# A change to a kernel

A Trainium2 kernel in raw Bass. Each change is traced through the code before it is run; then its result is given, and at the end why.

## The inputs

The reference program's inputs, by name, type and shape:

~~~text
x: float32 [16, 512, 128]
adj: float32 [512, 512]
L0_gnn_alpha_train: float32 [512]
L0_gnn_w: float32 [128, 128]
L0_gnn_d: float32 [128]
L0_gnn_fc_in_w: float32 [128, 128]
L0_gnn_fc_in_b: float32 [128]
L1_gnn_node_vec1: float32 [512, 10]
L1_gnn_node_vec2: float32 [10, 512]
L1_gnn_W: float32 [896, 128]
L1_gnn_b: float32 [128]
~~~

## The kernel

This version passes the check below. Parts that the changes do not touch are left out, as marked.

~~~python
import concourse.bass as bass
from concourse import mybir
from contextlib import ExitStack
from math import comb
def graph_resnorm_kernel(nc, x, xT, adjP, adjT, alpha, alphaB, wT, dvec, fcw, bin_, nv1T, nv2, W, bout, out):
    F32 = mybir.dt.float32
    F32R = mybir.dt.float32r
    ALU = mybir.AluOpType
    ACT = mybir.ActivationFunctionType
    AX = mybir.AxisListType
    P = nc.NUM_PARTITIONS
    B, N, D = x.shape
    NT = N // P
    GB = 4
    SIZES = (2, 4, 4, 4, 2)
    G = len(SIZES)
# ... lines 17 to 23 left out
    NP5 = 5
    PW = 3 * D
    NV = 4
    MIX = 3
    STAT = 2
    NORM1 = 3
    NORM2 = 4
# ... lines 31 to 33 left out
    with ctx:
# ... lines 35 to 38 left out
        def sem(name):
            return ctx.enter_context(nc.semaphore(name))
        def f32(ap):
            return ap.bitcast(F32)
# ... lines 43 to 46 left out
        WC = [sb(f"WP_{part}", [P, NP5 * D], F32R) for part in ("hi", "lo")]
        wp = sb("wp", [P, NP5, D])
# ... lines 49 to 51 left out
        bias_c = sb("bias_c", [P, D])
        bmean = sb("bmean", [P, 1])
        g_bias = sb("g_bias", [P, NT, D])
        s1 = sb("s1", [P, NT])
        gs1 = sb("gs1", [P, NT])
        s2 = sb("s2", [P, NT])
        a1 = sb("a1", [P, NT])
        a2 = sb("a2", [P, NT])
# ... lines 60 to 62 left out
        yT = [[sb(f"y{i}T_{part}", [P, 2, N], F32R) for part in ("hi", "lo")] for i in range(I3)]
        Z0 = sb("Z0", [P, NT, GB, D])
        Z1 = sb("Z1", [P, NT, GB, D])
# ... lines 66 to 69 left out
        sq = hs[:, 2:4, :, :]
        hT = [sb(f"hT_{part}", [P, 2, GB, D], F32R) for part in ("hi", "lo")]
        late = sb("late", [P, 4, GB, D])
        res = late[:, 0:2, :, :]
        outb = late[:, 2:4, :, :]
        adapt = [sb(f"adapt{i}", [P, 2, 2, D]) for i in range(2)]
        ss = [sb(f"ss{l}", [P, NT, GB]) for l in (1, 2)]
        var = [sb(f"var{l}", [P, NT, GB]) for l in (1, 2)]
        root = [sb(f"root{l}", [P, NT, GB]) for l in (1, 2)]
        inv = [sb(f"inv{l}", [P, NT, GB]) for l in (1, 2)]
        quo = [sb(f"quo{l}", [P, NT, GB]) for l in (1, 2)]
        sd = [sb(f"sd{l}", [P, NT, GB]) for l in (1, 2)]
        r2 = sb("r2", [P, NT, GB])
# ... lines 83 to 97 left out
        RF = sb("RF", [P, I3, J3, D])
        bias_sd = RF[:, 0, 0:2, :]
# ... lines 100 to 123 left out
        left = [pb(f"left{i}", [P, 512]) for i in range(2)]
        right_pair = pb("right_pair", [P, 2, 512])
        right = [right_pair[:, i, :] for i in range(2)]
        turn = pb("turn", [P, 512])
# ... lines 128 to 131 left out
        adj_loaded = [sem(f"adj_loaded{t}") for t in range(NT)]
        adjT_loaded = [sem(f"adjT_loaded{t}") for t in range(NT)]
        w_loaded, d_loaded, fcw_loaded, b_loaded = map(
            sem, ("w_loaded", "d_loaded", "fcw_loaded", "b_loaded"))
        alpha_loaded, row_loaded, nv_loaded, wp_loaded, bout_loaded = map(
            sem, ("alpha_loaded", "row_loaded", "nv_loaded", "wp_loaded", "bout_loaded"))
        idle_set = sem("idle_set")
        ident_step, gate_exp, gate_step, row_exp, row_ready, d_step = map(
            sem, ("ident_step", "gate_exp", "gate_step", "row_exp", "row_ready", "d_step"))
        at_ready, at_high, at_low, xd_low = map(
            sem, ("at_ready", "at_high", "at_low", "xd_low"))
        nv_zeroed, nv_high, nv_low, xts_scaled = map(
            sem, ("nv_zeroed", "nv_high", "nv_low", "xts_scaled"))
        a_scaled, a_ready, a_high, a_low = map(
            sem, ("a_scaled", "a_ready", "a_high", "a_low"))
        p_made, p_high, p_low = map(sem, ("p_made", "p_high", "p_low"))
        cp_made, cp_copied, fc_made, r_level, rc_high, rc_low = map(
            sem, ("cp_made", "cp_copied", "fc_made", "r_level", "rc_high", "rc_low"))
        binom_set = sem("binom_set")
        q_made, q_scaled, q_turned, q_copied = map(sem, ("q_made", "q_scaled", "q_turned", "q_copied"))
        v_init, v_step, v_made, v_rows, v_back, v_turned, v_copied, gb_made, gb_done = map(
            sem, ("v_init", "v_step", "v_made", "v_rows", "v_back", "v_turned", "v_copied", "gb_made",
                  "gb_done"))
        v_near, v_mid, h_full = map(sem, ("v_near", "v_mid", "h_full"))
        wp_step, wp_mean, wc_high, wc_low = map(sem, ("wp_step", "wp_mean", "wc_high", "wc_low"))
        z_made, relu_done, zmax_done, zneg_done, z_exp, zrec_done, a_done, coef_done, bias_step = map(
            sem, ("z_made", "relu_done", "zmax_done", "zneg_done", "z_exp", "zrec_done", "a_done", "coef_done",
                  "bias_step"))
        x_loaded = [sem(f"x_loaded{i}") for i in range(GB)]
        xt_loaded = [sem(f"xt_loaded{i}") for i in range(GB)]
        xs_high, xs_low, xts_high, xts_low = map(sem, ("xs_high", "xs_low", "xts_high", "xts_low"))
        left_made, left_drained, yT_high = map(sem, ("left_made", "left_drained", "yT_high"))
        right_made, right_copied, base_made, right_drained = map(
            sem, ("right_made", "right_copied", "base_made", "right_drained"))
# ... lines 166 to 178 stand in the diff
                 ("ATd", 1), ("AT", 0), ("C1@ACT",), ("ATd", 2), ("AT", 1), ("C2@ACT",), ("ATd", 3), ("AT", 2),
                 ("AT", 3), ("C34",), ("yf", 2), ("yf", 3), ("Rsum", 1), ("As", 0), ("yf", 4), ("Ah@POOL", 0),
                 ("splitx@POOL", 0), ("Ah@POOL", 1), ("y1@PE", 0), ("C58@PE",), ("splitxT@SP", 0), ("Ah@POOL", 2),
                 ("Ah@POOL", 3), ("splitxT@POOL", 0), ("splitx@ACT+DVE", 1), ("As@ACT", 1), ("Ah@ACT", 0),
                 ("y1@ACT+DVE", 0), ("As@DVE", 1), ("C58@ACT",), ("Ah@ACT", 1), ("Rsum", 2), ("Rsum", 3),
                 ("As@DVE", 2), ("Rsum", 4), ("Rsum", 5), ("y1@PE", 1), ("fc",), ("A2", 0), ("A2", 1), ("A2", 2),
                 ("A2", 3), ("As@DVE", 3), ("Rsum", 6), ("Rsum", 7), ("row",), ("y1@ACT+DVE", 1), ("As@ACT", 2),
                 ("As@ACT", 3), ("Ah@ACT", 2), ("Ah@ACT", 3), ("splitxT@POOL+SP", 1), ("splitx@SP", 0),
                 ("splitx@POOL", 1), ("A2e@ACT", 0), ("A2e@ACT", 1), ("RC@DVE",), ("A2e@DVE", 0), ("A2e@DVE", 1),
                 ("A2e", 2), ("A2e", 3), ("RC@ACT",), ("splitxT@ACT", 0), ("y2", 0), ("RClo",), ("A3", 0),
                 ("R@ACT+DVE", 0, 0), ("nv",), ("splitx@ACT+POOL", 2), ("splitxT@SP", 2), ("splitx@SP", 1),
                 ("splitx@SP", 2), ("R@ACT+DVE", 0, 1), ("splitxT@ACT", 1), ("splitx@DVE", 2), ("A3@PE+ACT", 1),
# ... lines 191 to 232 left out
                 ("ss1", 3, 0), ("nr2", 2, 2), ("sq1", 3, 1), ("out", 2, 2), ("ss1", 3, 1), ("sd1", 3, 0),
                 ("W", 3, 0, 0), ("O2", 3, 2), ("T", 3, 1), ("sd1", 3, 1), ("sq1", 3, 2), ("ss2", 2, 3), ("O2", 3, 3),
                 ("ss1", 3, 2), ("nr2", 2, 3), ("sq1", 3, 3), ("out", 2, 3), ("ss1", 3, 3), ("y1", 15),
                 ("W", 3, 0, 1), ("R", 14, 2), ("sq2", 3, 0), ("y2", 15), ("W", 3, 1, 0), ("T", 3, 2), ("R", 14, 3),
                 ("sd1", 3, 2), ("W", 3, 1, 1), ("ss2", 3, 0), ("sq2", 3, 1), ("R", 15, 0), ("R", 15, 1),
                 ("nr2", 3, 0), ("out@ACT+SP", 3, 0), ("ss2@DVE", 3, 1), ("out@DVE", 3, 0), ("W", 3, 2, 0),
                 ("ss2@ACT", 3, 1), ("out@SP", 3, 1), ("R@PE+DVE", 15, 2), ("sd1@DVE", 3, 3), ("T", 3, 3),
                 ("R@ACT", 15, 2), ("R", 15, 3), ("W", 3, 2, 1), ("nr2", 3, 1), ("sq2", 3, 2), ("out@ACT+DVE", 3, 1),
                 ("sd1@ACT", 3, 3), ("O1@PE+DVE", 4, 0), ("W@ACT+POOL", 3, 3, 0), ("O1@ACT+POOL", 4, 0), ("O1", 4, 1),
                 ("ss2", 3, 2), ("W@PE+DVE", 3, 3, 0), ("O1", 4, 2), ("nr2", 3, 2), ("O1", 4, 3), ("W", 3, 3, 1),
                 ("sq1", 4, 0), ("sq2", 3, 3), ("O2", 4, 0), ("O2", 4, 1), ("ss1@DVE", 4, 0), ("T", 4, 0),
                 ("ss1@ACT", 4, 0), ("sq1", 4, 1), ("out@SP", 3, 2), ("sd1@DVE", 4, 0), ("O2", 4, 2),
# ... lines 245 to 256 stand in the diff
                (stage, index) for (stage, _, only), index in mine
                if stage in names and (not only or "PE" in only.split("+")))}
# ... lines 259 to 264 stand in the diff
        def mix_set(g, u):
            return u % 2 if g == L else 0
        def mix_before(g, u, at):
            return at - 1 if g == L and u else at
        CP_READY = {p: 1 if p == 1 else 2 if p == 2 else 3 if p < 5 else 4 for p in range(1, STEPS)}
        def places_of(g, u):
# ... lines 271 to 283 stand in the diff
            return tile.rearrange("p b d -> p (b d)")
        def three(pe, bank, weights, moving, first, last):
            pe.matmul(bank, weights[0], moving[0], start=first, stop=False)
            pe.matmul(bank, weights[0], moving[1], start=False, stop=False)
            return pe.matmul(bank, weights[1], moving[0], start=False, stop=last)
        def split_done(engine, n):
            engine.wait_ge(xs_low if n >= 2 else xd_low, n - 1 if n >= 2 else n + 1)
        def run(engine, stages):
            for name, *index in ORDER:
                stage, _, only = name.partition("@")
                if stage in stages and (not only or engine in only.split("+")):
                    stages[stage](*index)
# ... lines 296 to 298 left out
        out_v = out.rearrange("b (p t) d -> p b t d", t=NT)
        @block.sync
        def _(sp):
            def load_x(n):
                if n >= GB:
                    split_done(sp, n - GB)
                sp.dma_start(x_in[:, n % GB, :], x_v[:, n:n + 1, :].squeeze(1)).then_inc(x_loaded[n % GB], 16)
            def load_xT(n):
                if n >= GB:
                    sp.wait_ge(xts_low, n - GB + 1)
                sp.dma_start(xt_in[:, n % GB, :], xT_v[:, n:n + 1, :].squeeze(1)).then_inc(xt_loaded[n % GB], 16)
            def load(t):
                sp.dma_start(AT[:, t, :], adjT[t:t + 1, :, :].squeeze(0)).then_inc(adjT_loaded[t], 16)
            load(0)
            sp.dma_start(alpha_in[:, :], alpha.rearrange("(p t) -> p t", t=NT)).then_inc(alpha_loaded, 16)
            sp.dma_start(dcol[:, 0:1], dvec.rearrange("(p a) -> p a", a=1)).then_inc(d_loaded, 16)
# ... lines 315 to 317 left out
            for t in range(NT):
                sp.dma_start(A[:, t, :], adjP[t:t + 1, :, :].squeeze(0)).then_inc(adj_loaded[t], 16)
            sp.dma_start(fcw_in[:, :], fcw).then_inc(fcw_loaded, 16)
            sp.dma_start(b_in[:, :], bin_.rearrange("(p a) -> p a", a=1)).then_inc(b_loaded, 16)
            sp.dma_start(gi_row[:, :], alphaB).then_inc(row_loaded, 16)
            load_xT(0)
            load_xT(1)
            sp.wait_ge(nv_zeroed, 2)
            for part in range(3):
                rows = slice(KS * part, KS * part + RANK)
                sp.dma_start(nv_in[0][rows, :], nv1T).then_inc(nv_loaded, 16)
                sp.dma_start(nv_in[1][rows, :], nv2).then_inc(nv_loaded, 16)
# ... lines 330 to 333 left out
            sp.dma_start(wp[:, 0:3, :], w_rows[:, 0:3, :]).then_inc(wp_loaded, 16)
            sp.wait_ge(cp_made, 1)
            sp.dma_start(wp_more[:, :, :], w_rows[:, 3:5, :]).then_inc(wp_loaded, 16)
            sp.dma_start(wp[:, 3:5, :], w_rows[:, 5:7, :]).then_inc(wp_loaded, 16)
            sp.dma_start(bias_in[:, :], bout).then_inc(bout_loaded, 16)
            def next_x(n):
                if n - 2 + GB < B and n >= 2:
                    load_x(n - 2 + GB)
            def next_xT(n):
                if n - 1 + GB < B and n >= 1:
# ... lines 344 to 363 stand in the diff
            act.dma_start(x_in[:, 0, :], x_v[:, 0:1, :].squeeze(1)).then_inc(x_loaded[0], 16)
            act.wait_ge(alpha_loaded, 16)
            nc.scalar.activation(esum[:, :, 0], alpha_in[:, :], ACT.Exp, scale=-1.0).then_inc(gate_exp, 1)
            def c1_copy():
                act.wait_ge(cp_made, 1)
                nc.scalar.activation(C1_SLOTS, turn[:, 0:2 * D].rearrange("p (k d) -> p k d", k=2),
                                     ACT.Copy).then_inc(cp_copied, 1)
            def c2_copy():
                act.wait_ge(cp_made, 2)
                nc.scalar.activation(C2_SLOTS, turn[:, 2 * D:4 * D].rearrange("p (k d) -> p k d", k=2),
                                     ACT.Copy).then_inc(cp_copied, 1)
            def c34_copy():
                act.wait_ge(cp_made, 3)
                nc.scalar.activation(CU[:, 2, :], turn[:, 2 * D:3 * D], ACT.Copy)
                nc.scalar.activation(CP[:, 3:5, :].rearrange("p k d -> p (k d)"), turn[:, 0:2 * D],
                                     ACT.Copy).then_inc(cp_copied, 1)
            def c58_copy():
                act.wait_ge(cp_made, 4)
                nc.scalar.activation(CP[:, 5:9, :].rearrange("p k d -> p (k d)"), tail[:, :],
                                     ACT.Copy).then_inc(cp_copied, 1)
            def at_split(t):
                act.wait_ge(at_ready, t + 1)
                nc.scalar.activation(TA[0][0][:, t, :], AT[:, t, :], ACT.Copy).then_inc(at_high, 1)
            def row_part():
                act.wait_ge(row_loaded, 16)
                nc.scalar.activation(gi_row[:, :], gi_row[:, :], ACT.Exp, scale=-1.0).then_inc(row_exp, 1)
            def nv_part():
                act.wait_ge(nv_loaded, 96)
                for i in range(2):
                    nc.scalar.activation(nv_s[i], nv_in[i], ACT.Copy).then_inc(nv_high, 1)
# ... lines 394 to 401 left out
            def power_high(k, mt, bank):
                act.wait_ge(p_made, NT * (k - 2) + mt + 1)
                nc.scalar.activation(TA[k - 1][0][:, mt, :], bank, ACT.Copy,
                                     scale=gcol[:, mt:mt + 1] if k == 3 else 1.0).then_inc(p_high, 1)
# ... lines 406 to 427 left out
            def split_x(n):
# ... lines 429 to 444 left out
            def inner(n, t):
                g, b = PLACE[n]
                act.wait_ge(right_made, NT * n + t + 1)
                if (g > 1 and b == 0 or g == 1 and b == FIRST_SLOT[0]) and t == 0:
                    act.wait_ge(left_drained, left_at[("O1", g - 1, NT - 1)] + 1)
# ... lines 450 to 452 left out
                nc.scalar.activation(Z1[:, t, b, :], bank[:, D:2 * D], ACT.Copy).then_inc(right_copied, 1)
            def outer1(g, t):
                act.wait_ge(left_drained, left_at[("O1", g, t)] + 1)
                if g:
                    act.wait_ge(left_made, left_at[("O2", g - 1, NT - 1)] + 1)
                z = slots_of(g)
                nc.scalar.activation(U[0][:, t, z.start * D:z.stop * D], flat(Z1[:, t, z, :]),
                                     ACT.Copy).then_inc(u_high, 1)
            def square1(g, u):
# ... lines 462 to 464 left out
                else:
                    act.wait_ge(left_drained, left_at[("O2", g, u)] + 1)
                nb = SIZES[g]
# ... lines 468 to 477 left out
                nc.scalar.activation(sq[:, 0, 0:nb, :], unit(h, g, u), ACT.Square).then_inc(sq1_done, 1)
            def root1(g, u):
                act.wait_ge(ss1_step, STAT * (NT * g + u + 1))
                nc.scalar.activation(root[0][:, u, 0:SIZES[g]], var[0][:, u, 0:SIZES[g]], ACT.Sqrt).then_inc(rt1_done, 1)
            def turned(g, u):
                q = NT * g + u
                act.wait_ge(turn_made, q + 1)
                if earlier(q) is not None:
# ... lines 486 to 505 stand in the diff
                    act.wait_ge(sd1_step, NORM1 * NT * G)
                    for b in range(SIZES[g]):
                        last = nc.scalar.activation(bias_sd[:, b, :], bias_c[:, :], ACT.Copy,
                                                    scale=sd[0][:, u, b:b + 1])
                    last.then_inc(bias_scaled, 1)
            def square2(g, u):
                q = NT * g + u
                nb = SIZES[g]
                if last_unit(g, u):
                    act.wait_ge(last_full, 1)
                else:
                    act.wait_ge(res_full, w_at[("W", g, u, nb // 2 - 1)] + 1)
                if g == L:
# ... lines 519 to 553 stand in the diff
            pool.wait_ge(ident_step, 1)
            nc.gpsimd.affine_select(out=ident[:, :], in_=ident[:, :], compare_op=ALU.not_equal, fill=1.0,
                                    base=0, pattern=[[-1, P]], channel_multiplier=1).then_inc(ident_step, 1)
            for k in range(STEPS + 1):
                last = nc.gpsimd.memset(binom[:, k:k + 1], float(comb(STEPS, k)))
            last.then_inc(binom_set, 1)
            for tile in nv_in:
                nc.gpsimd.memset(tile, 0.0).then_inc(nv_zeroed, 1)
            def a_split(t):
                pool.wait_ge(a_high, t + 1)
                nc.gpsimd.tensor_tensor(As[1][:, t, :], A[:, t, :], f32(As[0][:, t, :]),
                                        ALU.subtract).then_inc(a_low, 1)
            def wp_add():
                pool.wait_ge(wp_loaded, 48)
                pool.wait_ge(ident_step, 2)
                nc.gpsimd.tensor_tensor(wp[:, 0, :], wp[:, 0, :], ident[:, :], ALU.add).then_inc(wp_step, 1)
                nc.gpsimd.tensor_tensor(wp[:, 1:3, :], wp[:, 1:3, :], wp_more[:, :, :], ALU.add).then_inc(wp_step, 1)
            def wp_low():
                pool.wait_ge(wc_high, 1)
                nc.gpsimd.tensor_tensor(WC[1][:, :], wp[:, :, :].rearrange("p m d -> p (m d)"),
                                        f32(WC[0][:, :]), ALU.subtract).then_inc(wc_low, 1)
            def split_x(n):
# ... lines 576 to 578 left out
                nc.gpsimd.tensor_tensor(xs[1][:, n % 2, :, :].rearrange("p t d -> p (t d)"), x_in[:, n % GB, :],
                                        f32(xs[0][:, n % 2, :, :].rearrange("p t d -> p (t d)")),
                                        ALU.subtract).then_inc(xs_low, 1)
            def split_xT(n):
# ... lines 583 to 586 left out
                nc.gpsimd.tensor_tensor(xt, xt, gi_row[:, :], ALU.mult).then_inc(xts_scaled, 1)
                pool.wait_ge(xts_high, n + 1)
                nc.gpsimd.tensor_tensor(yT[0][1][:, n % 2, :], xt_in[:, n % GB, :], f32(yT[0][0][:, n % 2, :]),
                                        ALU.subtract).then_inc(xts_low, 1)
            def outer1(g, t):
# ... lines 592 to 594 left out
                nc.gpsimd.tensor_tensor(U[1][:, t, columns], flat(Z1[:, t, z, :]), f32(U[0][:, t, columns]),
                                        ALU.subtract).then_inc(u_low, 1)
            def base(t):
                pool.wait_ge(gb_done, 1)
                pool.wait_ge(base_made, NT * (STARTS[2] - 1) + t + 1)
                nc.gpsimd.tensor_tensor(
                    Z0[:, t, :, :], Z0[:, t, :, :],
                    g_bias[:, t, :].unsqueeze(1).to_broadcast([P, GB, D]), ALU.add).then_inc(base_full, 1)
            def h_bias(u):
                pool.wait_ge(gb_done, 1)
                pool.wait_ge(left_drained, left_at[("O2", 0, u)] + 1)
                hu = unit(h, 0, u)
# ... lines 607 to 623 stand in the diff
            v = nc.vector
            v.memset(idle, 0.0).then_inc(idle_set, 1)
            dve.wait_ge(ident_step, 2)
            v.tensor_scalar(CP[:, 0, :], ident[:, :], -1.0 / D, None, ALU.add).then_inc(r_level, 1)
            dve.wait_ge(r_level, 1)
            v.tensor_scalar(identdt[:, :], CP[:, 0, :], DT, None, ALU.mult).then_inc(r_level, 1)
            v.memset(Qc[:, :, :], 0.0).then_inc(q_scaled, 1)
            dve.wait_ge(gate_exp, 1)
            v.tensor_scalar(gi[:, :], esum[:, :, 0], 1.0, 2.0 / DT, ALU.add, ALU.mult).then_inc(gate_step, 1)
            dve.wait_ge(gate_step, 1)
            v.tensor_scalar(cog[:, :], gi[:, :], 1.0 - DT, -1.0, ALU.mult, ALU.add).then_inc(gate_step, 1)
            def at_diagonal(t):
# ... lines 636 to 638 left out
                v.scalar_tensor_tensor(AT[:, t, t * P:(t + 1) * P], ident[:, :], cog[:, t:t + 1],
                                       AT[:, t, t * P:(t + 1) * P], ALU.mult, ALU.add).then_inc(at_ready, 1)
            def at_split(t):
                dve.wait_ge(at_high, t + 1)
                v.tensor_tensor(TA[0][1][:, t, :], AT[:, t, :], f32(TA[0][0][:, t, :]),
                                ALU.subtract).then_inc(at_low, 1)
            def split_x(n):
                if n < 2:
                    dve.wait_ge(xs_high, n + 1)
                    v.tensor_tensor(xs[1][:, n, :, :].rearrange("p t d -> p (t d)"), x_in[:, n, :],
                                    f32(xs[0][:, n, :, :].rearrange("p t d -> p (t d)")),
                                    ALU.subtract).then_inc(xd_low, 1)
            def gate():
                v.reciprocal(gcol[:, :], gi[:, :]).then_inc(gate_step, 1)
                v.tensor_tensor(gi2[:, :], gi[:, :], gi[:, :], ALU.mult).then_inc(gate_step, 1)
                dve.wait_ge(gate_step, 4)
                v.tensor_scalar(ccol[:, :], gcol[:, :], -1.0, 1.0 - DT, ALU.mult, ALU.add).then_inc(gate_step, 1)
                v.tensor_scalar(epsg[:, :], gi2[:, :], EPS / 4, None, ALU.mult).then_inc(gate_step, 1)
# ... lines 657 to 675 left out
            def a_split(t):
# ... lines 677 to 689 left out
            def r_sum(p):
                dve.wait_ge(cp_copied, CP_READY[p])
                dve.wait_ge(r_level, p + 1)
                for k in range(STEPS - p):
                    acc = RF[:, k % I3, k // I3, :]
                    last = v.scalar_tensor_tensor(acc, CP[:, p, :], DT * comb(k + p, k),
# ... lines 696 to 700 left out
            def r_all():
# ... lines 702 to 704 left out
                for k in range(1, STEPS + 1):
                    p = STEPS - k
                    acc = RF[:, k % I3, k // I3, :]
                    fc = (turn, tail)[p // 4][:, (p % 4) * D:(p % 4 + 1) * D]
# ... lines 709 to 796 left out
            def inner(n, t):
                g, b = PLACE[n]
                at = NT * n + t
# ... lines 800 to 824 left out
            def outer2(g, u):
# ... lines 826 to 836 left out
                nb = SIZES[g]
                v.tensor_tensor(flat(unit(h, g, u)), left[left_at[("O2", g, u)] % 2][:, 0:nb * D],
                                flat(Z0[:, u, slots_of(g), :]), ALU.add).then_inc(left_drained, 1)
            def sum1(g, u):
                q, nb = NT * g + u, SIZES[g]
                dve.wait_ge(sq1_done, q + 1)
                if g < L:
                    v.tensor_reduce(ss[0][:, u, 0:nb], sq[:, 0, 0:nb, :], AX.X, ALU.add).then_inc(ss1_step, 1)
                    dve.wait_ge(ss1_step, STAT * q + 1)
                v.tensor_scalar(var[0][:, u, 0:nb], ss[0][:, u, 0:nb], 1.0 / (4 * D), epsg[:, u:u + 1],
                                ALU.mult, ALU.add).then_inc(ss1_step, 1 if g < L else STAT)
            def deviation1(g, u):
                q, nb = NT * g + u, SIZES[g]
                at, step = (slice(None), u, slice(0, nb)), NORM1 * q
                dve.wait_ge(rt1_done, q + 1)
                v.reciprocal(inv[0][at], root[0][at]).then_inc(sd1_step, 1)
                dve.wait_ge(sd1_step, step + 1)
                if g == L:
                    for b in range(nb):
                        one = (slice(None), u, slice(b, b + 1))
                        last = v.scalar_tensor_tensor(sd[0][one], var[0][one], inv[0][one], root[0][one],
                                                      ALU.mult, ALU.add)
                    last.then_inc(sd1_step, 2)
                    return
                v.tensor_tensor(quo[0][at], var[0][at], inv[0][at], ALU.mult).then_inc(sd1_step, 1)
                dve.wait_ge(sd1_step, step + 2)
                v.tensor_tensor(sd[0][at], quo[0][at], root[0][at], ALU.add).then_inc(sd1_step, 1)
# ... lines 864 to 874 stand in the diff
                    dve.wait_ge(coef_done, 1)
                if earlier(q) is not None and half == 0:
                    dve.wait_ge(out_ready, earlier(q) + 1)
# ... lines 878 to 903 stand in the diff
                v.scalar_tensor_tensor(r, pair[:, :, 2 * D:3 * D], s2[:, u:u + 1], r,
                                       ALU.mult, ALU.add).then_inc(mixed, 1)
            def sum2(g, u):
                q, nb = NT * g + u, SIZES[g]
                dve.wait_ge(sq2_done, q + 1)
                if g == L:
                    v.scalar_tensor_tensor(var[1][:, u, 0:nb], var[0][:, u, 0:nb], EPS, ss[1][:, u, 0:nb],
                                           ALU.mult, ALU.add).then_inc(ss2_step, STAT)
                    return
                v.tensor_reduce(ss[1][:, u, 0:nb], sq[:, 1, 0:nb, :], AX.X, ALU.add).then_inc(ss2_step, 1)
                dve.wait_ge(ss2_step, STAT * q + 1)
                v.scalar_tensor_tensor(var[1][:, u, 0:nb], var[0][:, u, 0:nb], 4 * D * EPS, ss[1][:, u, 0:nb],
                                       ALU.mult, ALU.add).then_inc(ss2_step, 1)
# ... lines 917 to 945 stand in the diff
                 "As": a_split, "A2e": power2, "Rsum": r_sum, "RC": r_all, "RClo": r_low, "A3": power3, "vec": vec, "vback": vec_back, "vecT": vecT, "gbias": bias_part, "soft": soft,
                 "softe": soft_root, "wp": wp_center, "coef": coef, "y1": y_low(1), "y2": y_low(2), "R": inner, "O1": outer1,
                 "O2": outer2, "ss1": sum1, "sd1": deviation1, "T": turned, "W": mix, "ss2": sum2, "nr2": norm2, "out": scale2})
        @block.tensor
        def _(pe):
            pe.wait_ge(idle_set, 1)
            for _ in range(3):
                pe.matmul(wide[:, 0, :], idle[:, 0:P], idle, start=True, stop=True)
            def c1():
                pe.wait_ge(d_step, 4)
                pe.matmul(turn[:, 0:2 * D], wTs[:, :], wT_in[:, :, :].rearrange("p k d -> p (k d)"),
                          start=True, stop=True).then_inc(cp_made, 1)
            def c2():
                pe.wait_ge(cp_copied, 1)
                pe.matmul(turn[:, 2 * D:4 * D], CU[:, 0, :], C1_SLOTS, start=True, stop=True).then_inc(cp_made, 1)
            def c34():
# ... lines 962 to 965 left out
            def c58():
# ... lines 967 to 969 left out
            def fc():
# ... lines 971 to 1040 left out
            def y_first(step):
# ... lines 1042 to 1083 left out
            def inner(n, t):
                at = NT * n + t
# ... lines 1086 to 1122 left out
            def turned(g, u):
# ... lines 1124 to 1126 left out
                else:
                    pe.wait_ge(left_drained, left_at[("O2", g, u)] + 1)
                if q:
                    pe.wait_ge(hT_low, q)
                for b in range(SIZES[g]):
                    last = pe.transpose(turn[:, b * P:(b + 1) * P], unit(h, g, u)[:, b, :], ident[:, :])
                last.then_inc(turn_made, 1)
            def mix(g, u, half):
                q, at = NT * g + u, w_at[("W", g, u, half)]
                pe.wait_ge(hT_low, q + 1)
                if at == 0:
                    pe.wait_ge(wc_low, 1)
                    pe.wait_ge(gb_done, 1)
                    pe.wait_ge(relu_done, NT)
                elif g == L and u == 1:
                    pe.wait_ge(left_drained, left_at[("O2", L, 2)] + 1)
                else:
# ... lines 1144 to 1157 stand in the diff
                    main(0)
# ... lines 1159 to 1165 stand in the diff
def kernel(x, adj, L0_gnn_alpha_train, L0_gnn_w, L0_gnn_d, L0_gnn_fc_in_w, L0_gnn_fc_in_b,
           L1_gnn_node_vec1, L1_gnn_node_vec2, L1_gnn_W, L1_gnn_b):
    import numpy as np
    import concourse.bacc as bacc
    from concourse.bass_utils import run_bass_kernel_spmd
    B, N, D = x.shape
    T = 4
    P = N // T
    x, nv1, adj = np.asarray(x), np.asarray(L1_gnn_node_vec1), np.asarray(adj)
    alpha = np.asarray(L0_gnn_alpha_train)
    tiled = adj.reshape(P, T, P, T)
# ... lines 1177 to 1202 left out
~~~

## The check

Each version is built for the chip and then run in the instruction-level simulator with its race detector on. The run must end, and the outputs must be finite and agree with the reference within bounds. A version can fail by a data race, a semaphore race, a deadlock, NaN or inf, wrong values, a read of memory that it has not written, or a refusal by the build. The simulator fills memory that was never written with NaN and refuses most reads of bytes that still belong to an earlier tile.

## Change 1, to the kernel above

~~~diff
--- before.py
+++ after.py
@@ -166,13 +166,12 @@
         u_high, u_low, base_full = map(sem, ("u_high", "u_low", "base_full"))
         sq1_done, ss1_step, rt1_done, sd1_step = map(sem, ("sq1_done", "ss1_step", "rt1_done", "sd1_step"))
         turn_made, hT_high, hT_low = map(sem, ("turn_made", "hT_high", "hT_low"))
-        wide_made, mixed, tail_taken, adapt_sum, res_full = map(
-            sem, ("wide_made", "mixed", "tail_taken", "adapt_sum", "res_full"))
+        wide_made, mixed, tail_taken, adapt_sum, part_sum, res_full = map(
+            sem, ("wide_made", "mixed", "tail_taken", "adapt_sum", "part_sum", "res_full"))
         sq2_done, ss2_step, rt2_done, nr2_step, out_ready = map(
             sem, ("sq2_done", "ss2_step", "rt2_done", "nr2_step", "out_ready"))
-        stored_half = sem("stored_half")
-        tail_made, bias_scaled, last_full, out_last = map(
-            sem, ("tail_made", "bias_scaled", "last_full", "out_last"))
+        tail_made, bias_scaled, last_taken, last_sum, last_full, out_last, out_pool = map(
+            sem, ("tail_made", "bias_scaled", "last_taken", "last_sum", "last_full", "out_last", "out_pool"))
         stored = [sem(f"stored{i}") for i in range(NT)]
         L = G - 1
         ORDER = [("gate",), ("wT",), ("ATd", 0), ("C1@PE",), ("yf", 0), ("C2@PE",), ("yf", 1), ("splitx@ACT+DVE", 0),
@@ -245,12 +244,11 @@
                  ("ss1@DVE", 4, 1), ("T", 4, 1), ("ss1@ACT", 4, 1), ("sd1@ACT", 4, 0), ("out@ACT", 3, 2),
                  ("sq1", 4, 2), ("ss2", 3, 3), ("out@DVE", 3, 2), ("sd1@DVE", 4, 1), ("O2", 4, 3), ("T", 4, 2),
                  ("ss1", 4, 2), ("sd1@ACT", 4, 1), ("nr2", 3, 3), ("sq1", 4, 3), ("W", 4, 0, 0), ("sd1", 4, 2),
-                 ("out@ACT+SP", 3, 3), ("out@SP", 4, 0), ("T@PE", 4, 3), ("W", 4, 1, 0), ("ss1@DVE", 4, 3),
-                 ("ss2@DVE", 4, 0), ("T@ACT+DVE", 4, 3), ("out@DVE", 3, 3), ("sq2", 4, 0), ("ss1@ACT", 4, 3),
-                 ("sd1@DVE", 4, 3), ("W", 4, 2, 0), ("ss2@ACT", 4, 0), ("sq2", 4, 1), ("sd1@ACT", 4, 3),
-                 ("ss2@DVE", 4, 1), ("W", 4, 3, 0), ("ss2@ACT", 4, 1), ("sq2", 4, 2), ("ss2", 4, 2), ("nr2", 4, 0),
-                 ("sq2", 4, 3), ("out@ACT+DVE", 4, 0), ("nr2", 4, 1), ("ss2", 4, 3), ("nr2", 4, 2), ("out", 4, 1),
-                 ("out", 4, 2), ("nr2", 4, 3), ("out", 4, 3)]
+                 ("out@ACT+SP", 3, 3), ("T@PE", 4, 3), ("W", 4, 1, 0), ("ss1@DVE", 4, 3), ("ss2@DVE", 4, 0),
+                 ("T@ACT+DVE", 4, 3), ("out@DVE", 3, 3), ("sq2", 4, 0), ("ss1@ACT", 4, 3), ("sd1@DVE", 4, 3),
+                 ("W", 4, 2, 0), ("ss2@ACT", 4, 0), ("sq2", 4, 1), ("sd1@ACT", 4, 3), ("ss2@DVE", 4, 1), ("WA", 4, 3),
+                 ("W", 4, 3, 0), ("ss2@ACT", 4, 1), ("sq2", 4, 2), ("ss2", 4, 2), ("sq2", 4, 3), ("ss2", 4, 3),
+                 ("nr2", 4, 2), ("out", 4, 0), ("out", 4, 1), ("out", 4, 2), ("nr2", 4, 3), ("out", 4, 3)]
         def places(*names):
             mine = [(name.partition("@"), index) for name, *index in ORDER]
             return {(stage, *index): i for i, (stage, index) in enumerate(
@@ -259,6 +257,8 @@
         left_at = places("y1", "y2", "O1", "O2")
         y_at = places("y1", "y2")
         w_at = places("W")
+        last_left = left[left_at[("O2", L, 3)] % 2][:, :].rearrange("p (t c) -> p t c", t=2)
+        last_parts = Z1[:, 0:2, 0:2, :]
         free_left = left[left_at[("O2", L, 2)] % 2]
         MIX_BANKS = [(wide, tail[:, :].rearrange("p (t c) -> p t c", t=2)),
                      (right_pair, free_left[:, :].rearrange("p (t c) -> p t c", t=2))]
@@ -271,13 +271,29 @@
             return {(u % 2, 0), (u % 2, 1)} if SIZES[g] == GB else {(u // 2, u % 2)}
         def unit(tile, g, u):
             return tile[:, u % 2, :, :] if SIZES[g] == GB else tile[:, u // 2, 2 * (u % 2):2 * (u % 2) + 2, :]
+        def own_place(g, u):
+            return g == L and u >= 2
+        def hT_unit(part, g, u):
+            if own_place(g, u):
+                return yT[0][part][:, 0, (u - 2) * 2 * D:(u - 1) * 2 * D].rearrange("p (b d) -> p b d", b=2)
+            return unit(hT[part], g, u)
+        def res_unit(g, u):
+            return Z1[:, u, 0:2, :] if own_place(g, u) else unit(res, g, u)
+        def out_unit(g, u):
+            return Z1[:, u, 0:2, :] if own_place(g, u) else unit(outb, g, u)
+        def scaled_part(u):
+            return Z0[:, u - 1, 0:2, :]
         def earlier(q):
             mine = places_of(*divmod(q, NT))
+            if own_place(*divmod(q, NT)):
+                return None
             return max((o for o in range(q) if places_of(*divmod(o, NT)) & mine), default=None)
         def slots_of(g):
             return slice(FIRST_SLOT[g], FIRST_SLOT[g] + SIZES[g])
         def columns_of(g):
             return slice(FIRST_SLOT[g] * D, (FIRST_SLOT[g] + SIZES[g]) * D + (0 if g else NV))
+        def scaled_by_act(g, u):
+            return g == L and u in (1, 2)
         def last_unit(g, u):
             return (g, u) == (L, NT - 1)
         def flat(tile):
@@ -344,20 +360,20 @@
                     load_xT(n - 1 + GB)
             def store(g, u):
                 q = NT * g + u
+                if (g, u) == (L, 1):
+                    sp.wait_ge(out_pool, 1)
+                else:
+                    sp.wait_ge(out_ready, q + 1 if q < NT * L + 2 else q)
                 if last_unit(g, u):
                     sp.wait_ge(out_last, 1)
-                    sp.dma_start(out_v[:, B - 1:B, u, :], unit(outb, g, u)[:, 1:2, :]).then_inc(stored[q % NT], 16)
-                    return
-                sp.wait_ge(out_ready, q + 1)
                 sp.dma_start(out_v[:, STARTS[g]:STARTS[g + 1], u, :],
-                             unit(outb, g, u)).then_inc(stored[q % NT], 16)
+                             out_unit(g, u)).then_inc(stored[q % NT], 16)
             run("SP", {"splitx": next_x, "splitxT": next_xT, "out": store})
             for n in range(B - 2, B):
                 if n + GB < B:
                     load_x(n + GB)
             for i in range(NT):
                 sp.wait_ge(stored[i], 16 * G)
-            sp.wait_ge(stored_half, 16)
         @block.scalar
         def _(act):
             act.dma_start(wT_in[:, 0, :], wT).then_inc(w_loaded, 16)
@@ -486,20 +502,28 @@
                     gb, ub = divmod(earlier(q), NT)
                     act.wait_ge(wide_made, w_at[("W", gb, ub, SIZES[gb] // 2 - 1)] + 1)
                 nb = SIZES[g]
-                nc.scalar.activation(flat(unit(hT[0], g, u)), turn[:, 0:nb * D], ACT.Copy).then_inc(hT_high, 1)
+                nc.scalar.activation(flat(hT_unit(0, g, u)), turn[:, 0:nb * D], ACT.Copy).then_inc(hT_high, 1)
             def mix(g, u, half):
                 at = w_at[("W", g, u, half)]
                 if last_unit(g, u):
-                    act.wait_ge(tail_made, 1)
-                else:
-                    act.wait_ge(wide_made, at + 1)
+                    return
+                act.wait_ge(wide_made, at + 1)
                 if at:
                     act.wait_ge(res_full, mix_before(g, u, at))
                 tail_v, parts = MIX_BANKS[mix_set(g, u)][1], adapt[mix_set(g, u)]
                 for m, factor in enumerate((a1, a2)):
                     last = nc.scalar.activation(parts[:, m, :, :], tail_v[:, :, m * D:(m + 1) * D],
                                                 ACT.Copy, scale=factor[:, u:u + 1])
+                if scaled_by_act(g, u):
+                    last = nc.scalar.activation(scaled_part(u), MIX_BANKS[mix_set(g, u)][0][:, :, D:2 * D],
+                                                ACT.Copy, scale=s1[:, u:u + 1])
                 last.then_inc(tail_taken, 1)
+            def mix_early(g, u):
+                act.wait_ge(tail_made, 1)
+                for m, factor in enumerate((a1, a2)):
+                    last = nc.scalar.activation(last_parts[:, m, :, :], last_left[:, :, m * D:(m + 1) * D],
+                                                ACT.Copy, scale=factor[:, u:u + 1])
+                last.then_inc(last_taken, 1)
             def deviation1(g, u):
                 if last_unit(g, u):
                     act.wait_ge(bias_step, 3)
@@ -519,35 +543,34 @@
                     if u == 0:
                         act.wait_ge(ss2_step, STAT * (q - 1) + 1)
                     for b in range(nb):
-                        last = nc.scalar.activation(sq[:, 1, b, :], unit(res, g, u)[:, b, :], ACT.Square,
+                        last = nc.scalar.activation(sq[:, 1, b, :], res_unit(g, u)[:, b, :], ACT.Square,
                                                     scale=(4 * D) ** -0.5, accum_out=ss[1][:, u, b:b + 1])
                     last.then_inc(sq2_done, 1)
                     return
                 if q:
                     act.wait_ge(ss2_step, STAT * (q - 1) + 1)
-                nc.scalar.activation(sq[:, 1, 0:nb, :], unit(res, g, u), ACT.Square).then_inc(sq2_done, 1)
+                nc.scalar.activation(sq[:, 1, 0:nb, :], res_unit(g, u), ACT.Square).then_inc(sq2_done, 1)
             def root2(g, u):
                 act.wait_ge(ss2_step, STAT * (NT * g + u + 1))
                 nc.scalar.activation(root[1][:, u, 0:SIZES[g]], var[1][:, u, 0:SIZES[g]], ACT.Sqrt,
                                      scale=1.0 / (4 * D) if g < L else 1.0).then_inc(rt2_done, 1)
             def scale2(g, u):
+                if (g, u) == (L, 1):
+                    return
                 q = NT * g + u
                 act.wait_ge(nr2_step, NORM2 * (q + 1))
                 o = earlier(q)
                 if o is not None:
                     act.wait_ge(stored[o % NT], 16 * (o // NT + 1))
                 for b in range(1 if last_unit(g, u) else SIZES[g]):
-                    last = nc.scalar.activation(unit(outb, g, u)[:, b, :], unit(res, g, u)[:, b, :], ACT.Copy,
+                    last = nc.scalar.activation(out_unit(g, u)[:, b, :], res_unit(g, u)[:, b, :], ACT.Copy,
                                                 scale=r2[:, u, b:b + 1])
                 last.then_inc(out_ready, 1)
-                if last_unit(g, u):
-                    act.wait_ge(out_ready, NT * G)
-                    act.dma_start(out_v[:, B - 2:B - 1, u, :], unit(outb, g, u)[:, 0:1, :]).then_inc(stored_half, 16)
             run("ACT", {"AT": at_split, "row": row_part, "nv": nv_part, "As": a_scale, "Ah": a_high_part, "A2e": power2, "RC": r_high,
                  "C1": c1_copy, "C2": c2_copy, "C34": c34_copy, "C58": c58_copy,
                  "A3": power3, "softe": soft_exp, "softn": soft_norm, "wp": wp_high, "splitx": split_x, "splitxT": split_xT,
                  "y1": y_high(1), "y2": y_high(2), "R": inner, "O1": outer1, "sq1": square1, "ss1": root1,
-                 "T": turned, "W": mix, "sd1": deviation1, "sq2": square2, "ss2": root2, "out": scale2})
+                 "T": turned, "W": mix, "WA": mix_early, "sd1": deviation1, "sq2": square2, "ss2": root2, "out": scale2})
         @block.gpsimd
         def _(pool):
             nc.gpsimd.memset(ident[:, :], 0.0).then_inc(ident_step, 1)
@@ -607,17 +630,39 @@
                 nc.gpsimd.tensor_tensor(
                     hu, hu, g_bias[:, u, :].unsqueeze(1).to_broadcast([P, SIZES[0], D]), ALU.add).then_inc(h_full, 1)
             def mix(g, u, half):
+                if last_unit(g, u):
+                    return
                 at = w_at[("W", g, u, half)]
-                r = unit(res, g, u)[:, 2 * half:2 * half + 2, :]
+                r = res_unit(g, u)[:, 2 * half:2 * half + 2, :]
                 pool.wait_ge(tail_taken, at + 1)
                 parts = adapt[mix_set(g, u)]
                 nc.gpsimd.tensor_tensor(parts[:, 0, :, :], parts[:, 0, :, :], parts[:, 1, :, :],
                                         ALU.add).then_inc(adapt_sum, 1)
                 pool.wait_ge(adapt_sum, at + 1)
-                if not last_unit(g, u):
-                    pool.wait_ge(mixed, MIX * (at + 1))
-                    nc.gpsimd.tensor_tensor(r, r, parts[:, 0, :, :], ALU.add).then_inc(res_full, 1)
-            run("POOL", {"Ah": a_split, "W": mix, "wpa": wp_add, "wp": wp_low, "splitx": split_x,
+                if scaled_by_act(g, u):
+                    nc.gpsimd.tensor_tensor(parts[:, 0, :, :], parts[:, 0, :, :], scaled_part(u),
+                                            ALU.add).then_inc(part_sum, 1)
+                    pool.wait_ge(part_sum, u)
+                pool.wait_ge(mixed, MIX * (at + 1))
+                nc.gpsimd.tensor_tensor(r, r, parts[:, 0, :, :], ALU.add).then_inc(res_full, 1)
+            def mix_early(g, u):
+                pool.wait_ge(last_taken, 1)
+                nc.gpsimd.tensor_tensor(last_parts[:, 0, :, :], last_parts[:, 0, :, :], last_parts[:, 1, :, :],
+                                        ALU.add).then_inc(last_sum, 1)
+                pool.wait_ge(last_sum, 1)
+                pool.wait_ge(bias_scaled, 1)
+                nc.gpsimd.tensor_tensor(last_parts[:, 0, :, :], last_parts[:, 0, :, :], bias_sd,
+                                        ALU.add).then_inc(last_sum, 1)
+            def scale2(g, u):
+                if (g, u) == (L, 1):
+                    pool.wait_ge(nr2_step, NORM2 * (NT * L + 3))
+                    o = earlier(NT * g + u)
+                    pool.wait_ge(stored[o % NT], 16 * (o // NT + 1))
+                    for b in range(SIZES[g]):
+                        last = nc.gpsimd.tensor_scalar(out_unit(g, u)[:, b, :], res_unit(g, u)[:, b, :],
+                                                       r2[:, u, b:b + 1], None, ALU.mult)
+                    last.then_inc(out_pool, 1)
+            run("POOL", {"Ah": a_split, "W": mix, "WA": mix_early, "out": scale2, "wpa": wp_add, "wp": wp_low, "splitx": split_x,
                  "splitxT": split_xT, "O1": outer1, "base": base, "hb": h_bias})
         @block.vector
         def _(dve):
@@ -864,11 +909,11 @@
             def turned(g, u):
                 dve.wait_ge(hT_high, NT * g + u + 1)
                 nb = SIZES[g]
-                v.tensor_tensor(flat(unit(hT[1], g, u)), turn[:, 0:nb * D],
-                                f32(flat(unit(hT[0], g, u))), ALU.subtract).then_inc(hT_low, 1)
+                v.tensor_tensor(flat(hT_unit(1, g, u)), turn[:, 0:nb * D],
+                                f32(flat(hT_unit(0, g, u))), ALU.subtract).then_inc(hT_low, 1)
             def mix(g, u, half):
                 q, at = NT * g + u, w_at[("W", g, u, half)]
-                r = unit(res, g, u)[:, 2 * half:2 * half + 2, :]
+                r = res_unit(g, u)[:, 2 * half:2 * half + 2, :]
                 pair = MIX_BANKS[mix_set(g, u)][0]
                 if at == 0:
                     dve.wait_ge(bias_step, 3)
@@ -878,26 +923,27 @@
                 if half == 0:
                     dve.wait_ge(sd1_step, NORM1 * (q + 1))
                 if last_unit(g, u):
-                    dve.wait_ge(bias_scaled, 1)
+                    dve.wait_ge(last_sum, 2)
                 dve.wait_ge(wide_made, at + 1)
                 if last_unit(g, u):
-                    v.scalar_tensor_tensor(r, pair[:, :, D:2 * D], s1[:, u:u + 1], bias_sd,
+                    v.scalar_tensor_tensor(r, pair[:, :, D:2 * D], s1[:, u:u + 1], last_parts[:, 0, :, :],
                                            ALU.mult, ALU.add).then_inc(mixed, 1)
                     dve.wait_ge(mixed, MIX * at + 1)
                     v.scalar_tensor_tensor(r, pair[:, :, 2 * D:3 * D], s2[:, u:u + 1], r,
                                            ALU.mult, ALU.add).then_inc(mixed, 1)
                     dve.wait_ge(mixed, MIX * at + 2)
-                    v.tensor_tensor(r, pair[:, :, 0:D], r, ALU.add).then_inc(mixed, 1)
-                    dve.wait_ge(adapt_sum, at + 1)
-                    dve.wait_ge(mixed, MIX * at + 3)
-                    v.tensor_tensor(r, r, adapt[mix_set(g, u)][:, 0, :, :], ALU.add).then_inc(last_full, 1)
+                    v.tensor_tensor(r, pair[:, :, 0:D], r, ALU.add).then_inc(last_full, 1)
                     return
                 for t in range(2):
                     b = 2 * half + t
-                    last = v.scalar_tensor_tensor(unit(res, g, u)[:, b, :], bias_c[:, :], sd[0][:, u, b:b + 1],
+                    last = v.scalar_tensor_tensor(res_unit(g, u)[:, b, :], bias_c[:, :], sd[0][:, u, b:b + 1],
                                                   pair[:, t, 0:D], ALU.mult, ALU.add)
                 last.then_inc(mixed, 1)
                 dve.wait_ge(mixed, MIX * at + 1)
+                if scaled_by_act(g, u):
+                    v.scalar_tensor_tensor(r, pair[:, :, 2 * D:3 * D], s2[:, u:u + 1], r,
+                                           ALU.mult, ALU.add).then_inc(mixed, 2)
+                    return
                 v.scalar_tensor_tensor(r, pair[:, :, D:2 * D], s1[:, u:u + 1], r,
                                        ALU.mult, ALU.add).then_inc(mixed, 1)
                 dve.wait_ge(mixed, MIX * at + 2)
@@ -917,29 +963,29 @@
             def norm2(g, u):
                 q, nb = NT * g + u, SIZES[g]
                 at, step = (slice(None), u, slice(0, nb)), NORM2 * q
+                if (g, u) == (L, 2):
+                    at, step = (slice(None), slice(0, 3), slice(0, nb)), NORM2 * NT * L
                 dve.wait_ge(rt2_done, q + 1)
                 v.reciprocal(inv[1][at], root[1][at]).then_inc(nr2_step, 1)
                 dve.wait_ge(nr2_step, step + 1)
-                if g == L:
+                if last_unit(g, u):
                     for b in range(nb):
                         one = (slice(None), u, slice(b, b + 1))
                         last = v.scalar_tensor_tensor(sd[1][one], var[1][one], inv[1][one], root[1][one],
                                                       ALU.mult, ALU.add)
                     last.then_inc(nr2_step, 2)
                 else:
-                    v.scalar_tensor_tensor(quo[1][at], var[1][at], 1.0 / (4 * D), inv[1][at],
+                    v.scalar_tensor_tensor(quo[1][at], var[1][at], 1.0 / (4 * D) if g < L else 1.0, inv[1][at],
                                            ALU.mult, ALU.mult).then_inc(nr2_step, 1)
                     dve.wait_ge(nr2_step, step + 2)
                     v.tensor_tensor(sd[1][at], quo[1][at], root[1][at], ALU.add).then_inc(nr2_step, 1)
                 dve.wait_ge(nr2_step, step + 3)
-                v.reciprocal(r2[at], sd[1][at]).then_inc(nr2_step, 1)
+                v.reciprocal(r2[at], sd[1][at]).then_inc(nr2_step, 9 if (g, u) == (L, 2) else 1)
             def scale2(g, u):
                 if last_unit(g, u):
-                    o = earlier(NT * g + u)
                     dve.wait_ge(nr2_step, NORM2 * NT * G)
-                    dve.wait_ge(stored[o % NT], 16 * (o // NT + 1))
                     for b in range(1, SIZES[g]):
-                        last = v.tensor_scalar(unit(outb, g, u)[:, b, :], unit(res, g, u)[:, b, :], r2[:, u, b:b + 1],
+                        last = v.tensor_scalar(out_unit(g, u)[:, b, :], res_unit(g, u)[:, b, :], r2[:, u, b:b + 1],
                                                None, ALU.mult)
                     last.then_inc(out_last, 1)
             run("DVE", {"splitx": split_x, "ATd": at_diagonal, "AT": at_split, "gate": gate, "wT": wT_part, "row": row_part, "nv": nv_part,
@@ -1144,14 +1190,12 @@
                     pe.wait_ge(mixed, MIX * mix_before(g, u, at))
                     pe.wait_ge(tail_taken, mix_before(g, u, at))
                 pair, tail_v = MIX_BANKS[mix_set(g, u)]
-                weights = [[unit(a, g, u)[:, 2 * half + t, :] for a in hT] for t in range(2)]
+                weights = [[hT_unit(part, g, u)[:, 2 * half + t, :] for part in range(2)] for t in range(2)]
                 def main(t):
                     return three(pe, pair[:, t, 0:PW], weights[t], [a[:, 0:PW] for a in WC], True, True)
                 def adaptive(t):
                     return three(pe, tail_v[:, t, :], weights[t], [a[:, PW:NP5 * D] for a in WC], True, True)
                 if last_unit(g, u):
-                    adaptive(0)
-                    adaptive(1).then_inc(tail_made, 1)
                     main(0)
                     main(1).then_inc(wide_made, 1)
                 else:
@@ -1159,7 +1203,13 @@
                     adaptive(0)
                     main(1)
                     adaptive(1).then_inc(wide_made, 1)
-            run("PE", {"C1": c1, "C2": c2, "C34": c34, "C58": c58, "fc": fc, "yf": y_first,
+            def mix_early(g, u):
+                pe.wait_ge(hT_low, NT * g + u + 1)
+                for t in range(2):
+                    last = three(pe, last_left[:, t, :], [hT_unit(part, g, u)[:, t, :] for part in range(2)],
+                                 [a[:, PW:NP5 * D] for a in WC], True, True)
+                last.then_inc(tail_made, 1)
+            run("PE", {"WA": mix_early, "C1": c1, "C2": c2, "C34": c34, "C58": c58, "fc": fc, "yf": y_first,
                  "A2": power2, "A3": power3, "vec": vec, "vback": vec_back,
                  "vecT": vecT, "gbias": bias_part, "soft": soft, "y1": y(1), "y2": y(2), "R": inner,
                  "O1": outer1, "O2": outer2, "T": turned, "W": mix})
~~~

### Trace

**Step 1. Hunks, in order.**
- Semaphores: adds `part_sum`, `last_taken`, `last_sum`, `out_pool`; drops `stored_half`.
- ORDER tail: new stage `("WA", 4, 3)`; the SP's early `out` (4,0) goes; `nr2` (4,0) and (4,1) go.
- Views: `last_left` is the `left` bank of O2(4,3); `last_parts` is `Z1[:, 0:2, 0:2, :]`.
- Helpers: hT of units (4,2), (4,3) goes to `yT[0]` slot 0; their res and outb to `Z1[:, u, 0:2, :]`; `scaled_part(u)` is `Z0[:, u-1, 0:2, :]`; `earlier` returns None there.
- SP: new waits in `store`, one store per unit.
- ACT: `turned`, `mix`, `mix_early`, `square2`, `scale2` change.
- POOL: `mix`, `mix_early`, and a new `scale2`.
- DVE: `turned`, `mix`, a batched `norm2`, `scale2`.
- PE: `mix` loses the adaptive part for the last unit; `mix_early` does it.

**Step 2. Mix indices.** The stage name is compared whole, so "WA" is not counted in `places("W")`. Call `w_at` of W(4,0) A; the others are A+1, A+2, A+3. PE at W(4,3) waits `mixed` for 3(A+2) and `tail_taken` for A+2, which covers W(4,1), the previous user of `right_pair`. At W(4,2) it waits 3(A+1) and A+1, covering W(4,0). For u = 1 and 2 DVE increments `mixed` by 1 and then 2, still 3 per mix. `tail_taken` hangs on the last ACT op, the new scaled read of the pair, so PE cannot overwrite it early.

**Step 3. Is `yT[0]` slot 0 free for hT?** It is [P, 2, 512]; u=2 uses columns 0:256 and u=3 256:512. Slot 0 last serves n=14. ACT writes after `turn_made`, which PE raises after its R matmuls for 14 in program order; the Trainium skill on TensorE states that matmuls complete in that order. POOL's low split of n=14 feeds those matmuls. DVE then waits `hT_high`. The `wide_made` wait lost with `earlier` = None guarded the old hT storage only.

**Step 4. Z1 and Z0 reuse.** Group 4's Z1 is read by ACT and POOL in outer1 to make U, which O2 consumes. `last_parts` is written after `tail_made`, behind `pe.wait_ge(hT_low, 20)`; T(4,3) itself waits `left_drained` of O2(4,3). Hence the U reads are over. Rows 0:2, row 2 and row 3 of Z1 do not overlap. `scaled_part(1)` and `scaled_part(2)` take Z0 rows 0 and 1, whose DVE reads in O2(4,0) and O2(4,1) precede the `left_drained` counts behind those units' transposes. Who writes before the reads? ACT writes `scaled_part` before `tail_taken`, and POOL waits on that.

**Step 5. `last_left`.** O2(4,2) and O2(4,3) are consecutive users of the two left banks, so `free_left` and `last_left` differ. PE's new write waits for `hT_low` 20, after DVE drained O2(4,3). Two 256-column groups fill one 512-column bank, one group finishing before the next starts, so clearing written bits does no harm. ACT waits `tail_made` before reading.

**Step 6. POOL.** For u=1: `adapt_sum`, then `part_sum` reaches 1; for u=2 it reaches 2; `pool.wait_ge(part_sum, u)` matches. The sum holds a1, a2 and s1 terms; DVE holds bias, main and s2 terms. In `mix_early`, `last_taken` 1, `last_sum` 1, `bias_scaled` 1, `last_sum` 2. DVE waits for 2, then adds s1, s2 and main terms: all terms are present once. All POOL operands are SBUF, as GpSimd requires.

**Step 7. Batched norm2.** At (4,2) `rt2_done` ≥ 19 covers units 0 to 2. `nr2_step` starts at 64: 65, 66, 67, then +9 gives 76 = 4·19. Unit (4,3) starts at 76: 77, 79, 80 = `NORM2 * NT * G`. The 1.0 factor agrees with group L's already scaled `var`. Overwritten `r2` rows were last read by ACT in group 3's outputs, before ACT's root for 4,2.

**Step 8. Output counts.** ACT skips (4,1), so `out_ready` is 17 after (4,0), 18 after (4,2), 19 after (4,3). SP waits 17, `out_pool` 1, then 18 and 19 with `out_last`. POOL waits `nr2_step` 76 and `stored[2]` ≥ 64, the store of (3,2) which shared that outb place. The fifth increment of `stored[2]` comes from (4,2), issued after SP saw `out_pool`; it cannot meet POOL's wait. Each `stored` ends at 80 = 16·G. The dropped DVE stored-wait guarded outb, now left alone; unit 3 scales Z1 row 3 in place, ACT b=0 and DVE b=1.

**Step 9. Can the queues lock?** DVE W(4,3) needs POOL's WA, which follows POOL W(4,2), which needs DVE W(4,2), earlier on DVE. POOL's WA also needs ACT's sd1(4,3) and WA. ACT's sq2(4,1), before them, needs POOL W(4,1). ACT `ss2` (4,1) needs DVE ss2(4,1), which needs only sq2(4,1). SP store (4,0) now comes after older stores only. No cycle appears.

**Step 10. Do ACT and DVE meet in one PSUM bank?** For u=1 and 2 ACT reads `MIX_BANKS[...][0][:, :, D:2*D]` while DVE reads `pair[:, t, 0:D]` and `2*D:3*D` of the same banks. Both wait `wide_made`; no line orders the two. Both are reads, the columns are disjoint, and neither alters data, so neither value depends on order. The Trainium skill's PSUM page does warn that on hardware even two simultaneous reads of one bank and quadrant collide. The check is the simulator, and whether its detector counts a read against a read is not shown. ACT's `inner` likewise takes `bank[:, D:2*D]` of the right bank; DVE's matching read and its waits are in left-out lines, so that gives no answer. The suspicion stays open.

**Step 11. Weighing.** Counts, aliases, values and queue orders agree. The one open access is the unordered read pair of step 10; no write is involved, so a conventional race check would let it through, while a bank-conflict check would name it as B. The riskiest new reuse otherwise is `last_left`, closed by `pe.wait_ge(hT_low, NT * g + u + 1)`. The forecast is a pass, with the shared-bank reads as the main risk.

Verdict before the run: it passes the check (chance of passing: 66 in 100).

### Result

The version failed with a data race.

~~~text
PsumBankConflict: PSUM bank conflict (core 0): DVE READ(right_pair) and the earlier Activation READ(right_pair) both use PSUM bank 2, partitions 0-31, and nothing orders them: the earlier instruction is Activation instruction #464 and engine DVE is only synchronized with Activation instructions through #453.
Prior Instruction I-1104 : ACT Activation out=[dt.float32@Z0_set:[[2048, 128], [1, 256]]] in=[dt.float32@right_pair_set+128:[[1024, 128], [512, 2], [1, 128]], 0, dt.float32@s1_set+1:[[4, 128], [1, 1]], 0] func=ActivationFunctionType.Copy  update:S[tail_taken]++1
Current Instruction I-2796 : DVE TensorScalarPtr wait:S[wide_made]>=30 out=[dt.float32@late_set+256:[[2048, 128], [1, 128]]] in=[dt.float32@bias_c_set:[[128, 128], [1, 128]], dt.float32@sd1_set+4:[[16, 128], [1, 1]], dt.float32@right_pair_set:[[1024, 128], [1, 128]]] op0=AluOpType.mult reverse0=False op1=AluOpType.add reverse1=False apply_transpose=False is_tensor_scalar_addr=False is_scalar_tensor_tensor=True is_tensor_tensor_scan=False negate_second_output=False 
~~~

## Trying a fix

Step 10's pair: DVE waits `wide_made>=30`, so `at` is 29, W(4,1); ACT #464 reads `right_pair` columns 128 on, DVE the same bank 2. The repair tried here orders them. `tail_taken` hangs on that ACT read; waiting for it also covers W(4,2) in `wide`.

~~~diff
--- before.py
+++ after.py
@@ -935,4 +935,6 @@
                     v.tensor_tensor(r, pair[:, :, 0:D], r, ALU.add).then_inc(last_full, 1)
                     return
+                if scaled_by_act(g, u):
+                    dve.wait_ge(tail_taken, at + 1)
                 for t in range(2):
                     b = 2 * half + t
~~~

DVE now starts on the pair only after ACT's last read of it, and PE still waits for both before writing again. ACT's W(4,1) and W(4,2) need only earlier stages, none of which wait on the same DVE mix, so no cycle appears. Later `tail_taken` increments follow the counted ones on ACT. The main risk is a second fault hidden in the new Z0, Z1 or `yT` storage. Chance of passing: 85 in 100.

The patched version passed the check.

The run confirms that the added wait closes the reported conflict and that no hidden fault shows in the check; the patched version was not run on a chip. It cures the fault by ordering the two reads in units (4,1) and (4,2). It gives up the overlap of DVE's mix with ACT's copies there. ACT could instead wait for `mixed` at `MIX * (at + 1)` before its scaled read; that was not run.

## Why change 1 failed

Two engines may not use one PSUM bank and 32-partition quadrant at the same time. The rule counts two reads and disjoint columns too. The PSUM page of the Trainium skill gives it: ScalarE and VectorE reads that meet raise `PSUM_COLLISION`, with status 1004 and mostly wrong data. A chip would be harmed if the reads overlap.

Before the change ACT's `mix` read only `tail_v`, and DVE alone read the main pair, s1 term included.

The trace in hindsight. Step 10 reached the right place and quoted the right columns, then left it open: "whether its detector counts a read against a read is not shown". Step 11 went wrong by assuming "a conventional race check would let it through", although the result reports this bank conflict between two reads as a data race. The PSUM page that step 10 itself cited counts such reads as collisions.

The printed code was enough: `wide_made` releases both readers, none of DVE's main-pair reads in units (4,1) and (4,2) waited on `tail_taken`, and ACT's `mix` does not wait on `mixed` for its own unit. Step 10's "neither value depends on order" does not hold for the chip, where colliding readers mostly get wrong data.

The counts of steps 2, 7 and 8 hold: with 28 mixes before group 4, A is 28, so `wide_made` at 30 is W(4,1); `nr2_step` goes from 64 to 76 to 80, and `out_ready` from 17 to 19.

To carry over. When a change lets two engines use one PSUM bank and 32-partition quadrant, check that waits order the two uses, even if both only read and their columns are disjoint.
